# A change to a kernel

A Trainium2 kernel in raw Bass. Each change is traced through the code before it is run; then its result is given, and at the end why.

## The inputs

From the reference program:

~~~python
kernel_name = 'mk_gnn_preln_d4_gnn_r8_7b6047'
~~~

The reference program's inputs, by name, type and shape:

~~~text
x: float32 [6250, 128]
src: int32 [200000]
dst: int32 [200000]
edge_attr_20: float32 [200000, 20]
edge_type_64: int32 [200000]
edge_weight1: float32 [200000, 1]
L0_gnn_W1: float32 [128, 128]
L0_gnn_b1: float32 [128]
L0_gnn_W2: float32 [128, 128]
L0_gnn_b2: float32 [128]
L1_gnn_W_in: float32 [128, 128]
L1_gnn_W_f1: float32 [20, 128]
L1_gnn_b_f1: float32 [128]
L1_gnn_W_f2: float32 [128, 128]
L1_gnn_b_f2: float32 [128]
L1_gnn_W_o1: float32 [128, 128]
L1_gnn_b_o1: float32 [128]
L1_gnn_W_o2: float32 [128, 128]
L1_gnn_b_o2: float32 [128]
L2_gnn_Wl: float32 [128, 128]
L2_gnn_bl: float32 [128]
L2_gnn_Wr: float32 [128, 128]
L2_gnn_br: float32 [128]
L2_gnn_We: float32 [1, 128]
L2_gnn_att: float32 [128]
L2_gnn_bias_out: float32 [128]
L2_gnn_bn_gamma: float32 [128]
L2_gnn_bn_beta: float32 [128]
L3_gnn_rel_embed_weight: float32 [64, 128]
L3_gnn_W: float32 [128, 128]
~~~

## The kernel

This version passes the check below. Parts that the changes do not touch are left out, as marked.

~~~python
from contextlib import ExitStack
import concourse.bass as bass
from concourse import mybir
F32 = mybir.dt.float32
BF16 = mybir.dt.bfloat16
I32 = mybir.dt.int32
ALU = mybir.AluOpType
ACT = mybir.ActivationFunctionType
AX = mybir.AxisListType.X
P = 128
NODES = 6250
D = 128
EDGES = 200000
RBF = 20
NTYPE = 64
# ... lines 16 to 19 left out
KG = 4
GE = KG * P
U = 4
NG = (EDGES // GE + 1 + WIN + U - 1) // U * U
# ... lines 24 to 26 left out
EP = P * J
# ... lines 28 to 35 left out
BIG = 2.0 ** 100
# ... lines 37 to 44 left out
NGA = (EDGES // GE + 2 * U) // (2 * U) * (2 * U)
# ... lines 46 to 48 left out
class Since:
    def __init__(self):
        self.counts = {}
    def __call__(self, sem):
        return self.counts.get(sem.name, 0)
    def cleared(self, sems):
        for sem in sems:
            self.counts[sem.name] = 0
    def passed(self, n, *sems):
        for sem in sems:
            self.counts[sem.name] = self(sem) + n
def program(nc, x, src, dst, attr, etype, weight, W1, b1, W2, b2, W_in, W_f1, b_f1, W_f2, b_f2,
            W_o1, b_o1, W_o2, b_o2, Wl, bl, Wr, br, We, att, bias_out, bn_g, bn_b, rel, WT3, out):
    since = Since()
    top = ExitStack()
    def sb(stack, name, shape, dt=F32):
        return stack.enter_context(nc.sbuf_tensor(name, shape, dt))
    def pb(stack, name, shape, dt=F32):
        return stack.enter_context(nc.psum_tensor(name, shape, dt))
    def sem(name, stack=top):
# ... lines 69 to 71 left out
    with top:
# ... lines 73 to 77 left out
        wrows = dram("weight_rows", [9, 2 * EP], BF16)
# ... lines 79 to 85 left out
        pair_bases = dram("pair_bases", [2, 2, NL])
        softs = dram("soft_groups", [NGA + 1, P, GE])
        iota_b = sb(top, "iota_b", [P, P], BF16)
# ... lines 89 to 95 stand in the diff
        store = sb(top, "list_store", [P, 14 * NL])
        on_one = lambda i, n: store[0:1, i * NL:(i + n) * NL].bitcast(I32).rearrange("a (i g) -> a i g", i=n)
        on_all = lambda i: store[:, i * NL:(i + 1) * NL]
# ... lines 99 to 102 left out
        for name, w in dict(W1=W1, W2=W2, W_in=W_in, W_f2=W_f2, W_o1=W_o1, W_o2=W_o2, Wl=Wl, Wr=Wr,
                            WT3=WT3).items():
            weights[name] = sb(top, "w_" + name, [P, D]), w
        w_f1 = sb(top, "w_f1", [RBF, D])
        rows = {}
        for name, b in dict(b1=b1, b2=b2, b_o1=b_o1, b_o2=b_o2, bl=bl, br=br).items():
            rows[name] = sb(top, "row_" + name, [1, D]), b
        wide = {}
        for name, b in dict(b_f2=b_f2, We=We, att=att, bias_out=bias_out, bn_g=bn_g, bn_b=bn_b).items():
            wide[name] = sb(top, "wide_" + name, [P, D]), b
        bf1, bf2 = sb(top, "bf1", [P, 1]), sb(top, "bf2", [3, GE], BF16)
        rel2 = sb(top, "rel2", [P, 2 * D], BF16)
        part_id = sb(top, "part_id", [P, 2])
        staging, staging_t = sb(top, "staging", [P, TILES * D]), sb(top, "staging_t", [P, TILES * D])
        chain = sem("chain")
        linked = [0]
        def link(eng, ins):
            linked[0] += 1
            ins.then_inc(chain, 1)
            eng.wait_ge(chain, linked[0])
        k = Kit()
        k.nc, k.since, k.link, k.chain, k.linked, k.sem, k.sb, k.pb = nc, since, link, chain, linked, sem, sb, pb
        k.x, k.out = x, out
        k.src, k.dst, k.attr, k.etype, k.weight = src, dst, attr, etype, weight
        k.erec, k.eattr, k.esrc, k.epos, k.tpos, k.mrec, k.table3, k.table, k.lists, k.bases = erec, eattr, esrc, epos, tpos, mrec, table3, table, lists, bases
        k.iota_b, k.iota_f, k.half_less, k.ident, k.ident_b, k.own_b, k.far_b = iota_b, iota_f, half_less, ident, ident_b, own_b, far_b
        k.pair_lists, k.pair_bases, k.softs, k.wrows, k.gtable = pair_lists, pair_bases, softs, wrows, gtable
        k.before, k.ones, k.ones_b, k.glist, k.gbase = before, ones, ones_b, glist, gbase
        k.gsame = gsame
        k.plan, k.pbase, k.pfresh, k.store = plan, pbase, pfresh, store
        k.count, k.first = ([sb(top, f"{n}{o}", [P, WP]) for o in range(2)] for n in ("count", "first"))
        k.scans = [sb(top, f"scan{i}", [P, WP]) for i in range(2)]
        k.mixed, k.mixed_i = sb(top, "mixed", [P, 1]), sb(top, "mixed_i", [P, 1], I32)
        k.rel, k.W_f1, k.b_f1 = rel, W_f1, b_f1
        k.weights, k.rows, k.wide, k.w_f1, k.bf1, k.rel2, k.part_id = weights, rows, wide, w_f1, bf1, rel2, part_id
        k.bf2 = bf2
        k.banks = pb(top, "banks", [P, 8, 512])
        k.psum = [k.banks[:, i, :] for i in range(8)]
        k.staging, k.staging_t = staging, staging_t
        k.src_win = k.staging[:, :].bitcast(BF16)[:, 0:J]
        k.src_id, k.src_base = k.staging_t[:, 0:NG], k.staging_t[:, NG:2 * NG]
        k.attr_copied = sem("attr_copied")
        k.xs = sb(top, "xs", [P, WIN, D])
        k.hs = sb(top, "hs", [P, WIN, D])
        k.acc = sb(top, "acc", [P, WP, MW])
        k.near = sb(top, "near", [P, WP, 3 * D], BF16)
        k.stat = [sb(top, f"stat{i}", [P, WIN]) for i in range(2)]
        k.top, k.begun, k.loading = top, sem("begun"), sem("loading")
        k.stage = {n: sem(n) for n in (
            "rel_ready", "onehot_ready", "onehot_turned", "onehotT_ready", "summed", "added",
            "attr_turned", "attrT_ready", "hidden_ready", "size_ready", "exps_ready", "logs_ready", "positive_ready",
            "soft_ready",
            "filter_ready", "far_ready", "message_ready",
# ... lines 156 to 162 stand in the diff
            "normed", "shifted", "high", "freed", "row_made", "row_out")}
        k.moments = staging[:, 0:6 * WIN].rearrange("p (w m) -> p w m", m=6)
        k.loads_in, k.gathered = ([sem(f"{n}{u}") for u in range(2 * U)] for n in ("loads_in", "gathered"))
        k.valid, k.part_row = sb(top, "valid", [P, 1]), sb(top, "valid_i", [P, 1], I32)
        k.group_lists = GroupLists(k, top)
# ... lines 168 to 190 left out
def split3(nc, link, hi, mid, lo, source, rest):
    link(nc.vector.tensor_copy(hi, source))
    link(nc.vector.tensor_tensor(rest, source, hi, ALU.subtract))
    link(nc.vector.tensor_copy(mid, rest))
    link(nc.vector.tensor_tensor(rest, rest, mid, ALU.subtract))
    link(nc.vector.tensor_copy(lo, rest))
def pack_edges(k, kept):
    nc, link, sb = k.nc, k.link, k.sb
# ... lines 199 to 210 left out
    with ExitStack() as own:
# ... lines 212 to 220 left out
        pick = sb(own, "pick", [P, P], BF16)
# ... lines 222 to 262 left out
        with nc.Block() as block:
# ... lines 264 to 296 left out
            def _(pool):
# ... lines 298 to 300 left out
                pool.memset(k.ident[:, :], 0.0).then_inc(made, 1)
# ... lines 302 to 323 left out
            def _(act):
                for half in range(2):
                    act.dma_start(rel_f[half * NTYPE:(half + 1) * NTYPE, :], k.rel).then_inc(rel_in, 16)
# ... lines 327 to 352 left out
            def _(pe):
# ... lines 354 to 359 left out
                for w in range(WIN):
                    pe.wait_ge(counted, w + 1)
                    for i, c in enumerate(chunks):
                        last = nc.tensor.matmul(tally_ps[:, 0:c.stop - c.start], pick[:, 64 - w:128 - w], seen[w % 2][:, c],
# ... lines 364 to 370 left out
            def _(dve):
# ... lines 372 to 382 left out
                link(dve, nc.vector.tensor_copy(k.iota_f[:, :], iota_i[:, :]))
                nc.vector.tensor_scalar(k.half_less[:, :], k.iota_f[:, 0:WP + 1], -1.0, 0.5, ALU.mult, ALU.add)
                nc.vector.memset(k.ones_b[:, :], 1.0)
# ... lines 386 to 392 stand in the diff
                nc.vector.tensor_scalar(k.valid[:, :], k.valid[:, :], float(LAST), None, ALU.is_lt)
                nc.vector.memset(k.moved_count[:, :], 0.0)
                nc.vector.memset(own_count[:, :], 0.0)
                dve.wait_ge(rel_in, 32)
                split3(nc, lambda ins: link(dve, ins), rel_hi[:, :], rel_mid[:, :], rel_lo[:, :], rel_f[:, :], relr[:, :])
# ... lines 398 to 403 stand in the diff
                dve.wait_ge(packed, 1)
                link(dve, nc.vector.tensor_scalar(ends[1][:, :], ends[1][:, :], 7, None, ALU.logical_shift_right))
                nc.vector.tensor_copy(win[0][:, :], ends[1][:, :]).then_inc(windowed, 1)
                dve.wait_ge(windowed, 1)
                for i, (a, b) in enumerate(parts):
# ... lines 409 to 432 left out
                for i in range(NB):
# ... lines 434 to 438 left out
                    left = by_window(rest[:, i % 2, :], n)
# ... lines 440 to 442 left out
                    nc.vector.tensor_tensor(lo, left, mid, ALU.subtract).then_inc(row_made, 1)
# ... lines 444 to 468 left out
        ranked, pos_ready, pos_out, moved, src_back = (sem(n) for n in ("ranked", "pos_ready", "pos_out", "moved", "src_back"))
# ... lines 470 to 473 left out
        with nc.Block() as block:
# ... lines 475 to 513 left out
            def _(sp):
                with if_mixed(sp):
# ... lines 516 to 530 left out
                    sp.wait_ge(moved, 1)
# ... lines 532 to 542 left out
            def _(pool):
                with if_mixed(pool):
# ... lines 545 to 556 left out
                    pool.sem_inc(moved, 1)
# ... lines 558 to 575 left out
        sb = lambda name, shape, dt=F32: k.sb(own, "lists_" + name, shape, dt)
# ... lines 577 to 596 left out
        k, nc, link = self.k, self.k.nc, self.k.link
# ... lines 598 to 634 left out
        k, nc, link = self.k, self.k.nc, self.k.link
# ... lines 636 to 651 left out
TILES = 7
# ... lines 653 to 655 left out
def sum_nodes(k):
# ... lines 657 to 664 left out
    with ExitStack() as own:
        sb = lambda name, shape: k.sb(own, "sum_" + name, shape)
        total, total_t, hidden_t = (sb(n, [P, 2, 4 * D]) for n in ("total", "total_t", "hidden_t"))
# ... lines 668 to 670 left out
        with nc.Block() as block:
# ... lines 672 to 680 left out
            def _(dve):
                nc.vector.memset(xs[:, WIN - 1, :], 0.0).then_inc(zeroed, 1)
                for step in range(NB + 3):
                    if step < NB:
# ... lines 685 to 689 left out
                        dve.wait_ge(x_in[next((i for i, (v, n) in enumerate(x_parts) if w < n), 3)], moved_in + 16)
# ... lines 691 to 703 left out
            def _(act):
                act.wait_ge(lists_in, i_in + 32)
                for step in range(NB + 1):
                    if step < NB:
# ... lines 708 to 710 left out
                        nc.scalar.activation(total_t[:, step % 2, 0:n], turn_ps[step % 2][:, 0:n], ACT.Copy).then_inc(turned_sb, 1)
# ... lines 712 to 747 left out
def lift_messages(k, plus, minus):
# ... lines 749 to 753 left out
    with ExitStack() as own:
        total_t, col = k.sb(own, "lift_t", [P, 2, 4 * D]), k.sb(own, "lift_b", [P, 1])
        turn_ps, lift_ps = k.psum[0:2], k.psum[2:4]
        with nc.Block() as block:
# ... lines 758 to 777 left out
            def _(act):
                act.wait_ge(lists_in, i_in + 16)
                for step in range(NB + 1):
                    if step < NB:
# ... lines 782 to 784 left out
                        nc.scalar.activation(total_t[:, step % 2, 0:n], turn_ps[step % 2][:, 0:n], ACT.Copy).then_inc(turned_sb, 1)
# ... lines 786 to 850 left out
def fresh_rows(k, near_W, near_bias=None, table_W=None, table_bias=None, rows=None):
# ... lines 852 to 854 left out
    q0, n0, t0, c0, m0, f0, g0, e0, i0, w0, o0 = (k.since(k.node[x]) for x in names)
    NB, biases = len(BLOCKS), [b for b in (near_bias, table_bias) if b]
    with ExitStack() as own:
        sb = lambda name, shape, dt=F32: k.sb(own, f"{near_W}_{name}", shape, dt)
# ... lines 859 to 862 left out
        turn_ps, near_ps, table_ps = k.psum[0:2], k.psum[2:4], k.psum[4:6]
        spread = lambda b, n: wide[b][:, :].unsqueeze(1).to_broadcast([P, n, D])
        with nc.Block() as block:
# ... lines 866 to 879 left out
            def _(dve):
# ... lines 881 to 893 left out
                for step in range(NB + 1):
# ... lines 895 to 908 left out
                    if i >= 0:
# ... lines 910 to 912 left out
                        left = by_window(rest[:, b, :], n)
# ... lines 914 to 919 left out
            def _(act):
# ... lines 921 to 923 left out
                for step in range(NB + 2):
# ... lines 925 to 930 left out
                    if 0 <= i < NB:
# ... lines 932 to 934 left out
                        nc.scalar.activation(fresh_t[:, i % 2, 0:n], turn_ps[i % 2][:, 0:n], ACT.Copy).then_inc(turned_sb, 1)
                    i = step - 2
                    if i >= 0:
# ... lines 938 to 941 left out
                        nc.scalar.activation(k.near[:, w:w + n, 0:D], by_window(near_ps[i % 2], n), ACT.Copy).then_inc(high, 1)
            @block.tensor
            def _(pe):
                for step in range(NB + 1):
# ... lines 946 to 953 left out
                    if i >= 0:
                        n = BLOCKS[i][1]
                        pe.wait_ge(turned_sb, c0 + i + 1)
                        pe.wait_ge(freed, e0 + max(i - 1, 0))
# ... lines 958 to 983 left out
def clear(k):
    sems = [*k.stage.values(), *k.rows_in]
# ... lines 986 to 992 left out
class Counts:
    def __init__(self, eng):
        self.eng, self.kept = eng, {}
    def turn(self):
# ... lines 997 to 1003 left out
class Stages:
    def __init__(self, k, leads):
        self.sems = [k.stage[name] for name in leads]
# ... lines 1007 to 1012 left out
    def wait(self, eng, now, sem, g, a, behind=0):
# ... lines 1014 to 1019 left out
        for lead, stage, late in stages:
# ... lines 1021 to 1039 left out
def skewed(eng, *stages, counts=None, turn=U, total=NG, exact=False, first=None):
    most = max(lead for lead, _ in stages)
    for n in range(-most, 0):
        for lead, stage in stages:
            if n + lead >= 0:
                stage(0, n + lead)
    if first:
        first()
    whole = total - 2 * turn if exact else total
    with eng.Fori(0, whole, turn) as g:
        if counts:
            counts.turn()
        for u in range(turn):
            for lead, stage in stages:
                stage(g, u + lead)
    for n in range(whole, total):
        for lead, stage in stages:
            if n + lead < total:
                stage(0, n + lead)
def in_slot(u, lead):
    return len(range(u, NG + lead, U))
def per_slot(since, sems, each, lead):
    for u, sem in enumerate(sems):
# ... lines 1063 to 1081 left out
def sum_targets(k):
    nc = k.nc
    LOAD, SENT, FREE = 10, 3, 0
    FETCH, HOT, SUM, ADD = 6, 2, 1, 0
    TAKE, ATTR, HIDDEN, POSITIVE, SOFT, STORE = 10, 7, 6, 5, 1, 0
    S, H = 2 * U, U
# ... lines 1088 to 1093 left out
    wait, start = stages.wait, stages.start
    loads_in, gathered = k.loads_in, k.gathered
    s_load, s_gather = [k.since(x) for x in loads_in], [k.since(x) for x in gathered]
    with ExitStack() as own:
        sb = lambda name, shape, dt=F32: k.sb(own, "t_" + name, shape, dt)
# ... lines 1099 to 1124 left out
        def slot_count(now, g, a, each, base=0):
# ... lines 1126 to 1129 left out
        with nc.Block() as block:
            @block.sync
            def _(sp):
                now = Counts(sp)
                sp.sem_inc(freed, S)
                moved = sp.snap(sp.value_load(k.mixed_i[0:1, 0:1], min_val=0, max_val=1) * EP)
                def load(g, a):
# ... lines 1137 to 1147 left out
                def send(g, a):
                    sp.wait_ge(gathered[a % S], slot_count(now, g, a, 16 * KG, s_gather[a % S]))
                    sp.sem_inc(arrived, 1)
                def free(g, a):
# ... lines 1152 to 1159 left out
                for u in range(S):
                    sp.wait_ge(loads_in[u], s_load[u] + len(range(u, NGA, S)) * 16)
            @block.gpsimd
            def _(pool):
                now = Counts(pool)
                pool.iota(lists.gi_i[:, :], pattern=[[1, KG]], base=0, channel_multiplier=KG).then_inc(numbered, 1)
                def gather(g, a):
                    u = a % S
                    pool.wait_ge(loads_in[u], slot_count(now, g, a, 16, s_load[u]))
# ... lines 1169 to 1256 left out
            def _(act):
# ... lines 1258 to 1264 left out
                moved = act.snap(act.value_load(k.mixed_i[0:1, 0:1], min_val=0, max_val=1) * EP)
                def load(g, a):
                    wait(act, now, summed, g, a, S)
                    fetch(act, moved + (pair_group(act, k, 0, g + a) - 1) * GE, ends[:, a % S, :, :], ends_in[a % S])
                def keep(g, a):
# ... lines 1270 to 1274 left out
                    nc.scalar.activation(k.acc[:, w, 0:D], cur[:, a % U, :].unsqueeze(1), ACT.Copy).then_inc(kept, 1)
# ... lines 1276 to 1284 left out
                def turn_attr(g, a):
# ... lines 1286 to 1289 left out
                    nc.scalar.activation(attr_t[:, a % 2, :], attr_ps[a % 2], ACT.Copy).then_inc(attrT_ready, 1)
# ... lines 1291 to 1313 left out
                for u in range(U):
                    act.wait_ge(soft_out[u], 16 + 16 * (NGA // U))
# ... lines 1316 to 1318 left out
            def _(pe):
# ... lines 1320 to 1325 left out
                def total(g, a):
# ... lines 1327 to 1357 left out
def sum_messages(k):
    nc, o = k.nc, 1
    LOAD, HOT, SUM, ADD = 6, 2, 1, 0
    S, H = 2 * U, U
    stages = Stages(k, dict(onehot_ready=HOT, summed=SUM, added=ADD, kept=ADD))
    onehot_ready, summed, added, kept = stages.sems
    wait, start = stages.wait, stages.start
    loads_in, by_pool = k.loads_in, k.gathered
    s_load, s_pool = [k.since(x) for x in loads_in], [k.since(x) for x in by_pool]
    with ExitStack() as own:
# ... lines 1368 to 1370 left out
        with nc.Block() as block:
            @block.sync
            def _(sp):
                now = Counts(sp)
                def load(g, a):
                    if a % 2 == 0:
                        wait(sp, now, summed, g, a, S)
                        e0 = first_edge(sp, k, o, g + a)
                        sp.dma_start(rows[:, a % S, :, :].rearrange("p q c -> p (q c)"),
                                     k.mrec[bass.ds(e0, GE), :].rearrange("(p q) c -> p (q c)", q=KG)).then_inc(loads_in[a % S], 16)
                skewed(sp, (LOAD, load), counts=now, turn=S)
                for u in range(0, S, 2):
                    sp.wait_ge(loads_in[u], s_load[u] + len(range(u, NG + LOAD, S)) * 16)
            @block.gpsimd
            def _(pool):
                now = Counts(pool)
                def load(g, a):
                    if a % 2:
                        wait(pool, now, summed, g, a, S)
                        pool.sem_inc(k.begun, 1)
                        e0 = first_edge(pool, k, o, g + a)
                        pool.dma_start(rows[:, a % S, :, :].rearrange("p q c -> p (q c)"),
                                       k.mrec[bass.ds(e0, GE), :].rearrange("(p q) c -> p (q c)", q=KG)).then_inc(by_pool[a % S], 16)
                skewed(pool, (LOAD, load), counts=now, turn=S)
                for u in range(1, S, 2):
                    pool.wait_ge(by_pool[u], s_pool[u] + len(range(u, NG + LOAD, S)) * 16)
            @block.vector
            def _(dve):
# ... lines 1399 to 1402 left out
                def one_hot(g, a):
                    u = a % S
                    in_sem, since = (by_pool[u], s_pool[u]) if u % 2 else (loads_in[u], s_load[u])
# ... lines 1406 to 1420 left out
            def _(act):
                now = Counts(act)
                start(act, kept)
                def keep(g, a):
# ... lines 1425 to 1429 left out
                    nc.scalar.activation(k.acc[:, w, 0:D], cur[:, a % U, :].unsqueeze(1), ACT.Copy).then_inc(kept, 1)
                skewed(act, (ADD, keep), counts=now, turn=S)
            @block.tensor
            def _(pe):
                now = Counts(pe)
                start(pe, summed)
                def total(g, a):
# ... lines 1437 to 1446 left out
def filter_messages(k):
    nc = k.nc
    HOT, TURN, FILTER, MESSAGE = 5, 4, 1, 0
    LOAD, SENT, FREE, S = 7, 3, 0, 2 * U
# ... lines 1451 to 1453 left out
    wait, start = stages.wait, stages.start
    loads_in, scattered = k.loads_in, k.gathered
# ... lines 1456 to 1458 left out
    with ExitStack() as own:
        sb = lambda name, shape, dt=F32: k.sb(own, "f_" + name, shape, dt)
# ... lines 1461 to 1465 left out
        rest, split = sb("rest", [3, D]), [sb(f"b_{n}", [3, D], BF16) for n in ("hi", "mid", "lo")]
# ... lines 1467 to 1474 left out
        def slot_count(now, g, a, each, base=0):
            return now(g, base + each * (a // S + 1), each // S)
        with nc.Block() as block:
            @block.sync
            def _(sp):
# ... lines 1480 to 1486 left out
                def place(g, a):
# ... lines 1488 to 1490 left out
                    sp.dma_start(pos[:, u, :], k.epos[bass.ds((g + a) * GE, GE), :].rearrange("(p q) c -> p (q c)", q=KG))\
                        .then_inc(loads_in[u], 16)
# ... lines 1493 to 1497 left out
                def free(g, a):
# ... lines 1499 to 1505 left out
            def _(pool):
                now = Counts(pool)
                def scatter(g, a):
# ... lines 1509 to 1511 left out
                    pool.wait_ge(loads_in[u], slot_count(now, g, a, 16, s_load[u]))
# ... lines 1513 to 1520 left out
            def _(dve):
# ... lines 1522 to 1549 left out
                def message(g, a):
# ... lines 1551 to 1563 left out
                    for q in range(KG):
                        span = slice(q * D, (q + 1) * D)
# ... lines 1566 to 1578 left out
            def _(act):
                now = Counts(act)
                start(act, onehotT_ready)
                moved = act.snap(act.value_load(k.mixed_i[0:1, 0:1], min_val=0, max_val=1) * EP)
                def load(g, a):
# ... lines 1584 to 1591 left out
                def turn(g, a):
                    wait(act, now, onehot_turned, g, a)
                    nc.scalar.activation(hot_t[:, a % U, :], hot_ps, ACT.Copy).then_inc(onehotT_ready, 1)
                skewed(act, (TURN, turn), (LOAD, load), counts=now, turn=S)
                for u in range(S):
                    act.wait_ge(rows_in[u], 32 * len(range(u, NG + LOAD, S)))
# ... lines 1598 to 1612 left out
            def _(pe):
# ... lines 1614 to 1616 left out
                def turn(g, a):
# ... lines 1618 to 1622 left out
                def filters(g, a):
# ... lines 1624 to 1627 left out
                    for q in range(KG):
                        span = slice(q * P, (q + 1) * P)
                        for part in range(3):
                            last = nc.tensor.matmul(far_ps[b][:, span], hot_t[:, u, span], k.near[:, w, part * D:(part + 1) * D]
# ... lines 1632 to 1634 left out
                    nc.tensor.matmul(filter_ps[b], k.ones_b[0:3, :], k.bf2[:, :], start=True, stop=False, skip_group_check=True)
# ... lines 1636 to 1639 left out
                skewed(pe, (TURN, turn), (FILTER, filters), counts=now, turn=S)
    for u in range(S):
        k.since.passed(16 * len(range(u, LASTG + 1, S)), loads_in[u])
        k.since.passed(16 * KG * len(range(u, LASTG + 1, S)), scattered[u])
def near_rows(pe, k, o, g, ps, hot_t, ready, value, stop=True):
# ... lines 1645 to 1648 left out
        for part in range(3):
            last = nc.tensor.matmul(ps[:, q * D:(q + 1) * D], hot_t[:, q * P:(q + 1) * P], k.near[:, w, part * D:(part + 1) * D]
                                    .rearrange("p a d -> p (a d)"), start=part == 0, stop=stop and part == 2)
# ... lines 1652 to 1658 stand in the diff
                            in1=SCORE, scores=SCORE, joined=JOIN, rested=JOIN, parted=JOIN, parts_turned=JOIN, parts_taken=JOIN,
                            spread=MAX, group_max=MAX, exp_in=MAX,
                            carried=MAX, weighed=MAX, shrink=MAX, prob_turned=MAX, prob_ready=SUM, summed=SUM, added=ADD, kept=ADD))
    (cols_ready, keys_spread, keys_taken, onehotT_ready, near_ready, in1, scores, joined, rested, parted, parts_turned, parts_taken,
     spread, group_max, exp_in, carried, weighed, shrink, prob_turned, prob_ready, summed, added, kept) = stages.sems
    wait, start = stages.wait, stages.start
    records_in, rows_here, rows_free = (k.stage[n] for n in ("records_in", "rows_here", "rows_free"))
    We, att = k.wide["We"][0], k.wide["att"][0]
    base, fresh = k.pbase[o], k.pfresh[o]
    XW = D + 4
# ... lines 1669 to 1683 stand in the diff
        loads_in, gathered = k.loads_in, k.gathered
        near_ps, spread_ps, prob_ps, key_ps, sum_ps = k.psum[0:2], k.psum[2:4], k.psum[4], k.psum[5], k.psum[6:8]
        parts_ps = [ps[0:3 * KG, 2 * P:3 * P] for ps in sum_ps]
        top_half = lambda col: col.bitcast(BF16)[:, 1:2].to_broadcast([P, P])
        high = lambda t: t.bitcast(BF16)[:, 1:2 * KG:2]
        flat = lambda t: t.rearrange("p a c -> p (a c)")
        s_load, s_gather = [k.since(x) for x in loads_in], [k.since(x) for x in gathered]
        def slot_count(now, g, a, each, base=0):
            return now(g, base + each * (a // S + 1), each // S)
        with nc.Block() as block:
            @block.sync
            def _(sp):
                now = Counts(sp)
                sp.sem_inc(rows_free, S)
                moved = sp.snap(sp.value_load(k.mixed_i[0:1, 0:1], min_val=0, max_val=1) * EP)
                def load(g, a):
                    u = a % S
# ... lines 1701 to 1707 stand in the diff
                def send(g, a):
                    sp.wait_ge(gathered[a % S], slot_count(now, g, a, 16 * KG, s_gather[a % S]))
                    sp.sem_inc(rows_here, 1)
# ... lines 1711 to 1717 stand in the diff
                def gather(g, a):
                    u = a % S
                    pool.wait_ge(loads_in[u], slot_count(now, g, a, 32, s_load[u]))
                    pool.wait_ge(rows_free, now(g, a + 1))
# ... lines 1722 to 1726 left out
                            .then_inc(gathered[u], 16)
                skewed(pool, (SENT, gather), counts=now, turn=S, total=NGA, exact=True)
            @block.vector
# ... lines 1730 to 1747 stand in the diff
                link(nc.vector.memset(cur[:, :, D + 1:D + 2], -LOW))
                start(dve, cols_ready, onehotT_ready, in1, scores, joined, rested, parted, group_max, exp_in, added)
                def columns(g, a):
                    group = pair_group(dve, k, o, g + a)
                    dve.wait_ge(records_in, in_order(group))
# ... lines 1753 to 1760 left out
                def meet(g, a):
# ... lines 1762 to 1764 left out
                    dve.wait_ge(rows_here, in_order(group))
# ... lines 1766 to 1768 left out
                    met = near_ps[b].rearrange("p (q d) -> p q d", d=D)
# ... lines 1770 to 1777 left out
                def join(g, a):
                    b = a % 2
                    wait(dve, now, scores, g, a)
                    wait(dve, now, parts_turned, g, a, 2)
                    nc.vector.tensor_tensor(score[:, b, 0, :], raw[:, b, :], line[:, b, :], ALU.add).then_inc(joined, 1)
                def rest(g, a):
                    b = a % 2
                    wait(dve, now, joined, g, a)
                    nc.vector.tensor_tensor(score[:, b, 1, :], score[:, b, 0, :], high(score[:, b, 0, :]), ALU.subtract).then_inc(rested, 1)
                def last_rest(g, a):
                    b = a % 2
                    wait(dve, now, rested, g, a)
                    nc.vector.tensor_tensor(score[:, b, 2, :], score[:, b, 1, :], high(score[:, b, 1, :]), ALU.subtract).then_inc(parted, 1)
                def node_max(g, a):
# ... lines 1792 to 1797 left out
                    nc.vector.tensor_reduce(gmax[:, :], spread_ps[b], AX, ALU.max).then_inc(group_max, 1)
# ... lines 1799 to 1808 left out
                skewed(dve, (JOIN, join), (SCORE, meet), (JOIN, rest), (HOT, one_hots), (JOIN, last_rest), (MAX, node_max),
                       (ADD, add), (COLS, columns), (SCORE, score_edges), counts=now, turn=S)
            @block.scalar
            def _(act):
                now = Counts(act)
                start(act, keys_taken, parts_taken, carried, weighed, shrink, prob_ready, kept)
                def take_prob(g, a):
                    b = a % 2
                    wait(act, now, prob_turned, g, a)
                    wait(act, now, summed, g, a, 2)
                    nc.scalar.activation(prob[:, b, :], prob_ps, ACT.Copy).then_inc(prob_ready, 1)
                def take_parts(g, a):
# ... lines 1821 to 1827 stand in the diff
                    wait(act, now, shrink, g, a, U)
                    nc.scalar.activation(before[:, u:u + 1], cur[:, (u - 1) % U, D + 1:D + 2], ACT.Identity,
                                         bias=fresh[:, bass.ds(g + a, 1)]).then_inc(carried, 1)
                def take_keys(g, a):
                    wait(act, now, keys_spread, g, a)
                    wait(act, now, onehotT_ready, g, a, 2)
                    nc.scalar.activation(keys[:, a % 2, :], key_ps, ACT.Copy).then_inc(keys_taken, 1)
                def weigh(g, a):
                    u, b = a % U, a % 2
                    wait(act, now, exp_in, g, a)
                    nc.scalar.activation(prob_t[:, b, :], spread_ps[b], ACT.Exp, bias=cur[:, u, D + 1:D + 2]).then_inc(weighed, 1)
# ... lines 1839 to 1842 left out
                def keep(g, a):
# ... lines 1844 to 1848 left out
                    nc.scalar.activation(k.acc[:, w, 0:D + 2], cur[:, a % U, 0:D + 2].unsqueeze(1), ACT.Copy).then_inc(kept, 1)
                skewed(act, (SUM, take_prob), (MAX, carry), (KEYS, take_keys), (MAX, weigh), (JOIN, take_parts), (ADD, keep),
                       counts=now, turn=S)
            @block.tensor
            def _(pe):
                now = Counts(pe)
                start(pe, keys_spread, near_ready, parts_turned, spread, prob_turned, summed)
# ... lines 1856 to 1863 left out
                def rows_near(g, a):
# ... lines 1865 to 1869 left out
                    for q in range(KG):
                        span = near_ps[b][:, q * D:(q + 1) * D]
                        for i in range(3):
                            nc.tensor.matmul(span, hot_t[:, h, q * P:(q + 1) * P], flat(k.near[:, w, i * D:(i + 1) * D]), start=i == 0, stop=False)
                        last = nc.tensor.matmul(span, flat(weight[:, slot, q:GE:KG]), term[:, :], start=False, stop=True)
                    last.then_inc(near_ready, 1)
                def turn_parts(g, a):
                    b = a % 2
                    wait(pe, now, parted, g, a)
                    wait(pe, now, parts_taken, g, a, 2)
                    columns = score[:, b, :, :].rearrange("p i q -> p (i q)").bitcast(BF16)[:, 1:6 * KG:2]
# ... lines 1881 to 1887 stand in the diff
                    for q in range(KG):
                        last = nc.tensor.matmul(spread_ps[b][:, q * P:(q + 1) * P], pick[:, q, :], parts_t[:, b, :],
                                                start=False, stop=q == KG - 1, skip_group_check=True)
                    last.then_inc(spread, 1)
                def turn_prob(g, a):
                    b = a % 2
                    wait(pe, now, weighed, g, a)
                    for q in range(KG):
                        last = nc.tensor.transpose(prob_ps[:, q * P:(q + 1) * P], prob_t[:, b, q * P:(q + 1) * P], k.ident[:, :])
# ... lines 1897 to 1906 left out
                skewed(pe, (MAX, spreads), (SUM, sums), (KEYS, spread_keys), (NEAR, rows_near), (JOIN, turn_parts), (MAX, turn_prob),
                       counts=now, turn=S)
    for u in range(S):
        k.since.passed(32 * len(range(u, NGA, S)), loads_in[u])
        k.since.passed(16 * KG * len(range(u, NGA, S)), gathered[u])
def relation(k):
    nc, o = k.nc, 1
    LOAD, HERE, SENT, FREE = 8, 7, 3, 0
    COLS, KEYS, HOT, NEAR, SCORE, MAX, WEIGH, ADD = 7, 6, 5, 4, 3, 2, 1, 0
    S, H = 2 * U, 4
# ... lines 1917 to 1921 left out
    wait, start = stages.wait, stages.start
    records_in, rows_here, rows_free = (k.stage[n] for n in ("records_in", "rows_here", "rows_free"))
    base, fresh = k.pbase[o], k.pfresh[o]
    XW = D + 4
    with ExitStack() as own:
        sb = lambda name, shape, dt=F32: k.sb(own, "r_" + name, shape, dt)
        rows, keys = sb("rows", [P, S, KG, MW - M_SRC], I32), sb("keys", [P, 2, 2, GE], BF16)
        rel, hide, kind = sb("rel", [P, S, KG]), sb("hide", [P, S, KG]), sb("kind", [P, S, KG])
        hot_t, kind_t = sb("hot_t", [P, H, GE], BF16), sb("kind_t", [P, H, GE], BF16)
        far = sb("far", [P, S, KG, XW])
        work, raw, score, peak = sb("work", [P, KG, D]), sb("raw", [P, KG]), sb("score", [P, S, KG]), sb("peak", [P, S])
        gmax, before, factor = sb("gmax", [P, 1]), sb("before", [P, S]), sb("factor", [P, S])
        prob, share = sb("prob", [P, S, KG]), sb("share", [P, 2, KG, P])
        cur = sb("cur", [P, S, XW])
        loads_in, gathered = k.loads_in, k.gathered
        near_ps, sum_ps, peak_ps, key_ps = k.psum[0:2], k.psum[2:4], k.psum[4:6], k.banks[:, 6:8, :]
# ... lines 1938 to 1940 left out
        def slot_count(now, g, a, each, base=0):
            return now(g, base + each * (a // S + 1), each // S)
        with nc.Block() as block:
            @block.sync
            def _(sp):
                now = Counts(sp)
                sp.sem_inc(rows_free, S)
                def load(g, a):
                    u = a % S
                    sp.dma_start(rows[:, u, :, :],
                                 k.mrec[bass.ds((g + a) * GE, GE), M_SRC:MW].bitcast(I32).rearrange("(p q) c -> p q c", q=KG))\
                        .then_inc(loads_in[u], 16)
                def here(g, a):
                    sp.wait_ge(loads_in[a % S], slot_count(now, g, a, 16, s_load[a % S]))
                    sp.sem_inc(records_in, 1)
                def send(g, a):
                    sp.wait_ge(gathered[a % S], slot_count(now, g, a, 16 * KG, s_gather[a % S]))
                    sp.sem_inc(rows_here, 1)
                def free(g, a):
                    sp.wait_ge(summed, pairs_until(sp, k, o, g + a))
                    sp.sem_inc(rows_free, 1)
                skewed(sp, (FREE, free), (LOAD, load), (HERE, here), (SENT, send), counts=now, turn=S, total=NGA, exact=True)
            @block.gpsimd
            def _(pool):
                now = Counts(pool)
                def gather(g, a):
                    u = a % S
                    pool.wait_ge(loads_in[u], slot_count(now, g, a, 16, s_load[u]))
                    pool.wait_ge(rows_free, now(g, a + 1))
# ... lines 1970 to 1977 left out
            def _(dve):
# ... lines 1979 to 1983 left out
                def columns(g, a):
                    u, f = a % S, bass.ds(g + a, 1)
                    group = pair_group(dve, k, o, g + a)
                    dve.wait_ge(records_in, in_order(group))
# ... lines 1988 to 1998 left out
                def score_edges(g, a):
# ... lines 2000 to 2002 left out
                    dve.wait_ge(rows_here, in_order(group))
# ... lines 2004 to 2043 left out
                skewed(dve, (HOT, one_hots), (ADD, add), (WEIGH, weigh), (SCORE, score_edges), (MAX, running_max), (COLS, columns),
                       counts=now, turn=S)
            @block.scalar
            def _(act):
                now = Counts(act)
                start(act, keys_taken, edge_term, weighed, shrink, kept)
                def take_keys(g, a):
                    wait(act, now, keys_spread, g, a)
                    wait(act, now, onehotT_ready, g, a, 2)
                    nc.scalar.activation(keys[:, a % 2, :, :], key_ps, ACT.Copy).then_inc(keys_taken, 1)
                def terms(g, a):
                    b = a % 2
                    wait(act, now, near_ready, g, a)
                    nc.scalar.activation(near_ps[b], near_ps[b], ACT.Tanh).then_inc(edge_term, 1)
# ... lines 2058 to 2065 left out
                def keep(g, a):
# ... lines 2067 to 2071 left out
                    nc.scalar.activation(k.acc[:, w, 0:D + 2], cur[:, a % S, 0:D + 2].unsqueeze(1), ACT.Copy).then_inc(kept, 1)
                skewed(act, (KEYS, take_keys), (NEAR, terms), (MAX, exps), (ADD, keep), counts=now, turn=S)
            @block.tensor
            def _(pe):
                now = Counts(pe)
                start(pe, keys_spread, near_ready, spread, summed)
                def spread_keys(g, a):
# ... lines 2079 to 2081 left out
                    for i, col in enumerate((rel, kind)):
# ... lines 2083 to 2086 left out
                def near(g, a):
# ... lines 2088 to 2091 left out
                    for q in range(KG):
                        span = slice(q * P, (q + 1) * P)
                        for part in range(3):
# ... lines 2095 to 2101 stand in the diff
                    u = a % S
                    wait(pe, now, scores, g, a)
                    wait(pe, now, group_max, g, a, 2)
                    nc.tensor.matmul(peak_ps[a % 2][:, 0:P], peak[:, u:u + 1].to_broadcast([P, P]), k.ident[:, :],
# ... lines 2106 to 2115 left out
                skewed(pe, (MAX, spreads), (KEYS, spread_keys), (NEAR, near), (WEIGH, sums), counts=now, turn=S)
def normalize_nodes(k):
# ... lines 2118 to 2128 left out
    with ExitStack() as own:
        mean, scale, square = k.sb(own, "bn_mean", [P, D]), k.sb(own, "bn_scale", [P, D]), k.sb(own, "bn_square", [P, 2, 4 * D])
        over = k.stat[0]
        with nc.Block() as block:
# ... lines 2133 to 2178 left out
            def _(act):
                for i in range(NB):
# ... lines 2181 to 2185 left out
                    else:
                        last.then_inc(sized, 1)
                        act.wait_ge(sized, z + 1)
                        nc.scalar.activation(hs[:, w, :], hs[:, w, :], ACT.Copy, scale=k.valid[:, :]).then_inc(bent, 1)
# ... lines 2190 to 2217 left out
def plain_rows(k):
# ... lines 2219 to 2222 left out
    with ExitStack() as own:
        mean2, gap, var, root, shift = (k.sb(own, "plain_" + n, [P, WIN]) for n in ("mean2", "gap", "var", "root", "shift"))
        rest = k.sb(own, "plain_rest", [P, 2, 4 * D])
        with nc.Block() as block:
# ... lines 2227 to 2235 left out
            def _(dve):
# ... lines 2237 to 2245 left out
                for i in range(NB):
                    w, n = BLOCKS[i]
                    hi, mid, lo = (k.near[:, w:w + n, p * D:(p + 1) * D] for p in range(3))
                    left = by_window(rest[:, i % 2, :], n)
# ... lines 2250 to 2272 left out
def relation_nodes(k):
# ... lines 2274 to 2278 left out
    with ExitStack() as own:
        col, row, top = k.sb(own, "top_col", [P, 1]), k.sb(own, "top_row", [1, 1]), k.sb(own, "top_all", [P, 1])
        turn_sb, low = k.sb(own, "turn_sb", [P, 2, 4 * D]), k.sb(own, "low", [P, 2, 4 * D])
        turn_ps, out_ps = k.psum[2:4], k.psum[4:6]
        with nc.Block() as block:
            @block.vector
            def _(dve):
# ... lines 2286 to 2291 left out
                nc.vector.tensor_scalar(stat[0][:, :], stat[0][:, :], top[:, :], 0.0, ALU.add, ALU.min).then_inc(rooted, 1)
# ... lines 2293 to 2314 left out
            def _(act):
                act.wait_ge(rooted, q + 3)
                nc.scalar.activation(stat[0][:, :], stat[0][:, :], ACT.Exp).then_inc(rooted, 1)
                for step in range(NB + 1):
                    if step < NB:
# ... lines 2320 to 2322 left out
                        nc.scalar.activation(turn_sb[:, step % 2, 0:n], turn_ps[step % 2][:, 0:n], ACT.Copy).then_inc(turned_sb, 1)
                    i = step - 1
                    if i >= 0:
# ... lines 2326 to 2328 left out
                        nc.scalar.activation(low[:, i % 2, 0:n], out_ps[i % 2][:, 0:n], ACT.Copy, scale=0.2).then_inc(bent, 1)
            @block.tensor
            def _(pe):
                pe.wait_ge(rooted, q + 1)
                nc.tensor.transpose(k.psum[0][0:1, 0:P], col[:, :], k.ident[:, :]).then_inc(based, 1)
# ... lines 2334 to 2385 left out
~~~

## The check

Each version is built for the chip and then run in the instruction-level simulator with its race detector on. The run must end, and the outputs must be finite and agree with the reference within bounds. A version can fail by a data race, a semaphore race, a deadlock, NaN or inf, wrong values, a read of memory that it has not written, or a refusal by the build. The simulator fills memory that was never written with NaN and refuses most reads of bytes that still belong to an earlier tile.

## Change 1, to the kernel above

~~~diff
--- before.py
+++ after.py
@@ -89,7 +89,7 @@
         iota_f, half_less = sb(top, "iota_f", [P, P]), sb(top, "half_less", [P, WP + 1])
         ident = sb(top, "ident", [P, P])
         ident_b = sb(top, "ident_b", [P, P], BF16)
-        own_b, far_b = sb(top, "own_b", [P, P], BF16), sb(top, "far_b", [1, P], BF16)
+        own_b, far_b = sb(top, "own_b", [P, P], BF16), sb(top, "far_b", [P, P], BF16)
         before = sb(top, "before", [P, P])
         ones = sb(top, "ones", [P, P])
         ones_b = sb(top, "ones_b", [P, P], BF16)
@@ -156,7 +156,7 @@
             "edge_term", "near_ready", "in1", "in2", "in3", "edge_dot", "scores", "spread", "group_max", "kept",
             "cols_ready", "carried", "leaned", "keys_spread", "keys_taken", "masked",
             "exp_in", "weighed", "shrink", "prob_turned", "prob_ready",
-            "records_in", "rows_here", "rows_free", "joined", "rested", "parted", "parts_turned", "parts_taken")}
+            "records_in", "rows_here", "rows_free", "weights_zeroed", "joined", "rested", "parted", "parts_turned", "parts_taken")}
         k.rows_in = [sem(f"rows_in{u}") for u in range(U)]
         k.node = {n: sem("node_" + n) for n in (
             "staged", "turned", "turned_sb", "lifted", "bent", "sized", "multiplied", "based", "renewed", "lists_in", "rooted",
@@ -386,7 +386,7 @@
                 nc.vector.memset(k.ones[:, :], 1.0).then_inc(cast, 1)
                 nc.vector.tensor_copy(k.ident_b[:, :], k.ident[:, :]).then_inc(cast, 1)
                 nc.vector.tensor_scalar(k.own_b[:, :], k.ident[:, :], BIG, None, ALU.mult)
-                nc.vector.memset(k.far_b[:, :], -BIG)
+                nc.vector.memset(k.far_b[:, :], -BIG / P)
                 link(dve, nc.vector.memset(pick[:, :], 0.0))
                 nc.vector.memset(pick[:, 64:65], 1.0)
                 link(dve, nc.vector.tensor_copy(k.valid[:, :], k.part_row[:, :]))
@@ -398,6 +398,7 @@
                 nc.vector.tensor_copy(k.rel2[0:NTYPE, 0:D], rel_hi[0:NTYPE, :])
                 nc.vector.tensor_copy(k.rel2[NTYPE:P, 0:D], rel_mid[NTYPE:P, :])
                 nc.vector.tensor_copy(k.rel2[0:NTYPE, D:2 * D], rel_lo[0:NTYPE, :])
+                nc.vector.memset(k.rel2[NTYPE:P, D:2 * D], 0.0)
                 nc.vector.tensor_copy(k.part_id[:, 0:1], part_i[:, :])
                 link(dve, nc.vector.tensor_scalar(part_i[:, :], part_i[:, :], NTYPE - 1, None, ALU.bitwise_and))
                 nc.vector.tensor_copy(k.part_id[:, 1:2], part_i[:, :])
@@ -1652,7 +1653,7 @@
     return last
 def gat_edges(k):
     nc, o = k.nc, 0
-    LOAD, HERE, SENT, FREE = 8, 7, 3, 0
+    LOAD, WEIGHT, HERE, SENT, FREE = 8, 7, 6, 3, 0
     COLS, KEYS, HOT, NEAR, SCORE, JOIN, MAX, SUM, ADD = 8, 7, 6, 5, 4, 3, 2, 1, 0
     S, H = 2 * U, 2 * U
     stages = Stages(k, dict(cols_ready=COLS, keys_spread=KEYS, keys_taken=KEYS, onehotT_ready=HOT, near_ready=NEAR,
@@ -1669,15 +1670,15 @@
     with ExitStack() as own:
         sb = lambda name, shape, dt=F32: k.sb(own, "a_" + name, shape, dt)
         rows, rel = sb("rows", [P, S, KG, RW]), sb("rel", [P, S, KG])
-        weight = sb("weight", [9, S, GE], BF16)
+        weight = sb("weight", [P, S, GE], BF16)
         keys, hot_t = sb("keys", [P, 2, GE], BF16), sb("hot_t", [P, H, GE], BF16)
         far = sb("far", [P, S, KG, XW])
         spare = k.store[:, 10 * NL:14 * NL]
         work, prob_t = (spare[:, i:i + n * GE].rearrange("p (b c) -> p b c", b=b) for i, n, b in ((0, 1, KG), (GE, 2, 2)))
-        att8, term, left, *split = (k.staging_t[0:p, i * D:(i + 1) * D] for i, p in enumerate((P, 9, 9, 9, 9, 9)))
+        att8, term, left, *split = (k.staging_t[0:p, i * D:(i + 1) * D] for i, p in enumerate((P,) * 6))
         term, split, even = term.bitcast(BF16)[:, 0:D], [t.bitcast(BF16)[:, 0:D] for t in split], sb("even", [P, 1])
         raw, line, score = sb("raw", [P, 2, KG]), sb("line", [P, 2, KG]), sb("score", [P, 2, 3, KG])
-        pick, parts_t, which = sb("pick", [3 * KG, KG, P], BF16), sb("parts_t", [3 * KG, 2, P], BF16), sb("which", [16, KG])
+        pick, parts_t, which = sb("pick", [P, KG, P], BF16), sb("parts_t", [P, 2, P], BF16), sb("which", [P, KG])
         gmax, before, bounded, factor = sb("gmax", [P, 1]), sb("before", [P, U]), sb("bounded", [P, U]), sb("factor", [P, U])
         cur = k.staging[:, 0:U * XW].rearrange("p (u c) -> p u c", u=U)
         prob = sb("prob", [P, 2, GE])
@@ -1701,7 +1702,11 @@
                     e0 = moved + (g + a) * GE
                     sp.dma_start(rows[:, u, :, :].rearrange("p q c -> p (q c)"),
                                  k.erec[bass.ds(e0, GE), :].rearrange("(p q) c -> p (q c)", q=KG)).then_inc(loads_in[u], 16)
-                    sp.dma_start(weight[:, u, :], k.wrows[:, bass.ds(e0, GE)]).then_inc(loads_in[u], 16)
+                def weigh_in(g, a):
+                    if isinstance(g, int) and a == 0:
+                        sp.wait_ge(k.stage["weights_zeroed"], 1)
+                    u = a % S
+                    sp.dma_start(weight[0:9, u, :], k.wrows[:, bass.ds(moved + (g + a) * GE, GE)]).then_inc(loads_in[u], 16)
                 def here(g, a):
                     sp.wait_ge(loads_in[a % S], slot_count(now, g, a, 32, s_load[a % S]))
                     sp.sem_inc(records_in, 1)
@@ -1711,7 +1716,7 @@
                 def free(g, a):
                     sp.wait_ge(summed, pairs_until(sp, k, o, g + a))
                     sp.sem_inc(rows_free, 1)
-                skewed(sp, (FREE, free), (LOAD, load), (HERE, here), (SENT, send), counts=now, turn=S, total=NGA, exact=True)
+                skewed(sp, (FREE, free), (LOAD, load), (WEIGHT, weigh_in), (HERE, here), (SENT, send), counts=now, turn=S, total=NGA, exact=True)
             @block.gpsimd
             def _(pool):
                 now = Counts(pool)
@@ -1730,18 +1735,20 @@
             def _(dve):
                 now = Counts(dve)
                 link = lambda ins: k.link(dve, ins)
-                link(nc.vector.tensor_tensor(which[:, :], k.ident[0:16, 0:KG], k.ident[0:16, KG:2 * KG], ALU.add))
-                link(nc.vector.tensor_tensor(which[:, :], which[:, :], k.ident[0:16, 2 * KG:3 * KG], ALU.add))
+                nc.vector.memset(weight[:, :, :], 0.0).then_inc(k.stage["weights_zeroed"], 1)
+                nc.vector.memset(parts_t[:, :, :], 0.0)
+                link(nc.vector.tensor_tensor(which[:, :], k.ident[:, 0:KG], k.ident[:, KG:2 * KG], ALU.add))
+                link(nc.vector.tensor_tensor(which[:, :], which[:, :], k.ident[:, 2 * KG:3 * KG], ALU.add))
                 for q in range(KG):
-                    nc.vector.tensor_scalar(pick[:, q, :], k.ones_b[0:3 * KG, :], which[0:3 * KG, q:q + 1], None, ALU.mult)
-                split3(nc, link, split[0][:, :], split[1][:, :], split[2][:, :], We[0:9, :], left[:, :])
+                    nc.vector.tensor_scalar(pick[:, q, :], k.ones_b[:, :], which[:, q:q + 1], None, ALU.mult)
+                split3(nc, link, split[0][:, :], split[1][:, :], split[2][:, :], We[:, :], left[:, :])
                 nc.vector.tensor_scalar(att8[:, :], att[:, :], 0.8, None, ALU.mult)
                 nc.vector.scalar_tensor_tensor(work[:, 0, :], We[:, :], 0.2, att[:, :], ALU.mult, ALU.mult, accum_out=even[:, :])
-                link(nc.vector.tensor_tensor(which[0:9, 0:3], k.ident[0:9, 0:9:3], k.ident[0:9, 1:9:3], ALU.add))
-                link(nc.vector.tensor_tensor(which[0:9, 0:3], which[0:9, 0:3], k.ident[0:9, 2:9:3], ALU.add))
-                link(nc.vector.tensor_scalar(term[:, :], split[0][:, :], which[0:9, 0:1], None, ALU.mult))
+                link(nc.vector.tensor_tensor(which[:, 0:3], k.ident[:, 0:9:3], k.ident[:, 1:9:3], ALU.add))
+                link(nc.vector.tensor_tensor(which[:, 0:3], which[:, 0:3], k.ident[:, 2:9:3], ALU.add))
+                link(nc.vector.tensor_scalar(term[:, :], split[0][:, :], which[:, 0:1], None, ALU.mult))
                 for i in (1, 2):
-                    link(nc.vector.scalar_tensor_tensor(term[:, :], split[i][:, :], which[0:9, i:i + 1], term[:, :], ALU.mult, ALU.add))
+                    link(nc.vector.scalar_tensor_tensor(term[:, :], split[i][:, :], which[:, i:i + 1], term[:, :], ALU.mult, ALU.add))
                 link(nc.vector.memset(k.acc[:, :, :], 0.0))
                 link(nc.vector.memset(k.acc[:, :, D + 1:D + 2], -LOW))
                 link(nc.vector.memset(cur[:, :, :], 0.0))
@@ -1821,7 +1828,7 @@
                     b = a % 2
                     wait(act, now, parts_turned, g, a)
                     wait(act, now, spread, g, a, 2)
-                    nc.scalar.activation(parts_t[:, b, :], parts_ps[b], ACT.Copy).then_inc(parts_taken, 1)
+                    nc.scalar.activation(parts_t[0:3 * KG, b, :], parts_ps[b], ACT.Copy).then_inc(parts_taken, 1)
                 def carry(g, a):
                     u = a % U
                     wait(act, now, exp_in, g, a, 1)
@@ -1881,7 +1888,7 @@
                     nc.tensor.matmul(parts_ps[b], columns, k.ident_b[:, :], start=True, stop=True).then_inc(parts_turned, 1)
                 def spreads(g, a):
                     b = a % 2
-                    nc.tensor.matmul(spread_ps[b], k.far_b[:, :], k.ones_b[0:1, 0:1].to_broadcast([1, GE]), start=True, stop=False,
+                    nc.tensor.matmul(spread_ps[b], k.far_b[:, :], k.ones_b[:, 0:1].to_broadcast([P, GE]), start=True, stop=False,
                                      skip_group_check=True)
                     nc.tensor.matmul(spread_ps[b], k.own_b[:, :], hot_t[:, a % H, :], start=False, stop=False, skip_group_check=True)
                     wait(pe, now, parts_taken, g, a)
@@ -2095,7 +2102,7 @@
                             nc.tensor.matmul(near_ps[b][:, span], hot_t[:, h, span], k.near[:, w, part * D:(part + 1) * D]
                                              .rearrange("p a d -> p (a d)"), start=part == 0, stop=False)
                         nc.tensor.matmul(near_ps[b][:, span], kind_t[:, h, span], k.rel2[:, 0:D], start=False, stop=False)
-                        last = nc.tensor.matmul(near_ps[b][:, span], kind_t[0:NTYPE, h, span], k.rel2[0:NTYPE, D:2 * D],
+                        last = nc.tensor.matmul(near_ps[b][:, span], kind_t[:, h, span], k.rel2[:, D:2 * D],
                                                 start=False, stop=True)
                     last.then_inc(near_ready, 1)
                 def spreads(g, a):
~~~

### Trace

1. Hunks in order.
 - `far_b` becomes `[P, P]` BF16.
 - `k.stage` gains `weights_zeroed`.
 - `far_b` is filled with `-BIG / P`.
 - `k.rel2[NTYPE:P, D:2 * D]` gets a zero memset.
 - `gat_edges` leads become LOAD 8, WEIGHT 7, HERE 6.
 - `weight`, `pick`, `parts_t`, `which` and the five narrow `staging_t` slices grow to P partitions.
 - The weight DMA moves from `load` into `weigh_in`, with a wait on `weights_zeroed` and destination `weight[0:9, u, :]`; `skewed` gets the stage.
 - DVE gets memsets of `weight` and `parts_t`, and its setup runs over P partitions.
 - `take_parts` writes `parts_t[0:3 * KG, b, :]`.
 - The `far_b` matmul and relation's last `rel2` matmul contract over 128 rows.

2. `far_b` value. BIG = 2^100 and P = 2^7, so each row holds -2^93, exact in BF16. `k.ones_b[:, 0:1].to_broadcast([P, GE])` is 1.0 on every row, since `nc.vector.memset(k.ones_b[:, :], 1.0)` fills the whole tensor. The product sums 128 copies of -2^93; every partial sum is a multiple m·2^93 with m ≤ 128, exact in fp32 in any order, giving -2^100. The next matmul adds `own_b` = 2^100 at hot positions, so those return to exactly 0 before the scores are added. The output is [128, 512] fp32, one bank. Both operands are SBUF with 128 rows. Closed by the exactness.

3. Space. A tensor of fewer partitions reserves its bytes on all 128, so `far_b` stays at 256 bytes per partition, `weight` at 8·512·2 = 8192, `pick` at 1024, `parts_t` at 512, `which` at 16. Nothing grows.

4. `staging_t` slices. Six slices of D = 128 end at column 768, below TILES·D = 896. Do the wider rows destroy something live? Those contents could therefore not be whole afterwards. Every slice is written before read: `split3` writes hi, then rest (`left`), mid, lo; `tensor_scalar` writes `term` before the two accumulating forms read it.

5. `which`, `pick`, `term` on the added rows. `which[:, 0:4]` is ident columns 0:4 + 4:8 + 8:12, zero for rows 12 to 127, so `pick` is zero there. Rows 0 to 11 keep their values. Then `k.ident[:, 0:9:3]`, `1:9:3` and `2:9:3` (columns 0,3,6 / 1,4,7 / 2,5,8) are three wide and zero for rows 9 up, so `term` is finite zero there, provided `We` is finite on all rows. `We` was already read whole in `work[:, 0, :], We[:, :], 0.2, att[:, :]`, with the result accumulated for all partitions. All inputs start at partition 0, so the Trainium skill's hang over two SBUF inputs in different quadrants is not met.

6. `parts_t`. Rows 12 to 127 are read by `spreads` and written only by `memset(parts_t, 0.0)`. ACT writes rows 0:12. Is ACT after the memset? `take_parts` waits `parts_turned`; PE raises that after waiting `parted`; DVE raises `parted` in `last_rest`, many linked setup instructions later. The memset has no link of its own, but the following linked `tensor_tensor` makes DVE wait for `chain`; the skill says VectorE is strict FIFO and that the next op does not start until the pipe empties (the first setup ops all start in one quadrant). Closed. Zero times zero contributes nothing.

7. `weight` memset against the DMA. Prologue: n = -8 runs `load(0, 0)`; n = -7 runs `load(0, 1)`, then `weigh_in(0, 0)`, where `isinstance(g, int) and a == 0` holds, so SP waits `weights_zeroed` >= 1. Later weight DMAs follow on the same SP program, so all eight slots are issued after the completed memset. The memset is DVE's first instruction after `link` is defined and waits on nothing from SP. No cycle. In the loop a starts at 7, and in the tail a is large, so the wait occurs once. The semaphore belongs to `k.stage.values()`, which `clear` lists. Rows 9 to 127 stay zero; PE reads them only after DVE-raised signals later than the memset.

8. Semaphore `loads_in[u]`. Slot 0: rows DMA +16 at n = -8, weight DMA +16 at n = -7, `here(0)` waits 32 at n = -6. Next use of slot 0: rows for group 8 at iteration 0, weights for group 8 at iteration 1, `here(8)` waits 64 at iteration 2. Group 8's first increment follows `free(0)`, hence the summing of group 0, hence `gather(0)` on Pool, whose wait of 32 has passed. The wait of 32 needs both DMAs. Each slot still gets 32 per group, as `k.since.passed(32 * ...)` counts. Slot reuse for weights: group n+7 at iteration n, where the previous user n-1 was freed one iteration earlier. No overwrite.

9. Does HERE = 6 close a cycle? `here(G)` now runs at SP iteration G-6, after `free(G-6)`, so it needs the pairs of group G-6 summed. DVE asks for it in `columns(p+8)` at its iteration p. Reading `pairs_until` as the pairs through that group, and with at least one pair per group, groups G-5 to G hold at least six pairs ending no earlier than p+8's group, so the last pair of G-6 is at most p+2. Is `summed(p+2)` reachable before `columns(p+8)`?
 DVE order at iteration p: join(p+3), meet, rest, one_hots, last_rest(p+3), node_max(p+2), add(p), then columns. So `parted(p+3)` and the maxima for p+2 are already raised. ACT weighs p+2 and takes parts p+3 in iteration p; PE does turn_parts(p+3) and turn_prob(p+2) in iteration p; ACT's take_prob(p+2) opens iteration p+1; PE's iteration p+1 runs spreads(p+3), then sums(p+2). PE's `spread_keys(p+7)` needs columns of iteration p-1 only. So it is reachable, with no slack left.

10. Start and the intermediate SP work. `here(6)` is at iteration 0 after `free(0)`; DVE asks for group 6 at n = -2, after `node_max(0)` in the same pass, which fits. Between the two frees SP also runs `send(group(p)+4)` at iteration group(p)+1, needing a gather whose records and `rows_free` (initially S = 8) are earlier. `meet` relations are unchanged, since SENT = 3. The body of `pairs_until` is left out, so the exact margin rests on that reading. Tail: `n + lead < total` gives each group both DMAs and one `here`.

11. `rel2`. Rows 64 to 127, columns D:2D are now zeroed by DVE on partitions 64 up, in `pack_edges`, a block before relation. `kind_t` is `[P, H, GE]` and already read whole by the preceding matmul with `k.rel2[:, 0:D]`. The added rows multiply finite one-hots by zero. Closed.

12. Weighing. No definite fault is found. The riskiest places are the tightened `here` lead, closed by `node_max` standing before `columns` in DVE's list, and the DMA into freshly zeroed `weight`, closed by `sp.wait_ge(k.stage["weights_zeroed"], 1)`. What remains is the unseen `pairs_until`, where a later count would mean a hang. The forecast is that the version passes.

Verdict before the run: it passes the check (chance of passing: 86 in 100).

### Result

The version passed the check. It also gave the right result on a Trainium2 chip.

## Why change 1 passed

A near version failed with a data race:

~~~text
RaceCondition: Single-core race (core 0)
READ(a_score) without proper synchronization with prior op WRITE(a_score) which is DVE instruction #10831, but this READ is only synchronized with DVE instructions through #10828.
Prior Instruction I-18511 : DVE TensorTensor wait:S[joined]>=14 out=[dt.float32@a_score_set+4:[[24, 128], [1, 4]]] in=[dt.float32@a_score_set:[[24, 128], [1, 4]], dt.bfloat16@a_score_set+1:[[48, 128], [2, 4]]] op=AluOpType.subtract  update:S[rested]++1
[cut]
~~~

From that version to this one:

~~~diff
--- before.py
+++ after.py
@@ -157,5 +157,5 @@
             "cols_ready", "carried", "leaned", "keys_spread", "keys_taken", "masked",
             "exp_in", "weighed", "shrink", "prob_turned", "prob_ready",
-            "records_in", "rows_here", "rows_free", "joined", "rested", "parted", "parts_turned", "parts_taken")}
+            "records_in", "rows_here", "rows_free", "weights_zeroed", "joined", "rested", "parted", "parts_turned", "parts_taken")}
         k.rows_in = [sem(f"rows_in{u}") for u in range(U)]
         k.node = {n: sem("node_" + n) for n in (
@@ -1705,5 +1705,5 @@
                 def weigh_in(g, a):
                     if isinstance(g, int) and a == 0:
-                        sp.wait_ge(rested, 1)
+                        sp.wait_ge(k.stage["weights_zeroed"], 1)
                     u = a % S
                     sp.dma_start(weight[0:9, u, :], k.wrows[:, bass.ds(moved + (g + a) * GE, GE)]).then_inc(loads_in[u], 16)
@@ -1736,5 +1736,5 @@
                 now = Counts(dve)
                 link = lambda ins: k.link(dve, ins)
-                nc.vector.memset(weight[:, :, :], 0.0).then_inc(rested, 1)
+                nc.vector.memset(weight[:, :, :], 0.0).then_inc(k.stage["weights_zeroed"], 1)
                 nc.vector.memset(parts_t[:, :, :], 0.0)
                 link(nc.vector.tensor_tensor(which[:, :], k.ident[:, 0:KG], k.ident[:, KG:2 * KG], ALU.add))
~~~

The change could most easily have broken at the zeroing of `weight`: DVE clears all 128 rows while SP's DMAs fill rows 0 to 8. SP reaches `weigh_in(0, 0)` at n = -7, where `sp.wait_ge(k.stage["weights_zeroed"], 1)` holds it. Every later weight DMA follows in SP's program, so none is issued before the memset completes. DVE issues that memset before any wait on SP, so no cycle forms.

The near version signalled the memset with `rested`. That semaphore already counts the `rest` subtractions, and `last_rest` trusts it through `wait(dve, now, rested, g, a)`. One foreign increment puts every such wait one count low: the wait for a pair is met without that pair's subtract.

The message fits. Prior instruction I-18511 writes `a_score_set+4`, the second part of `score`, and ends in `update:S[rested]++1`. A read of `a_score` is synchronized only through #10828, short of #10831. The reader is not named; it is likely `last_rest`, reading `score[:, b, 1, :]`.

The deciding rule comes from the code: a counted wait holds only if its value includes every increment that can come before the one it waits for. A Trainium skill page adds that the VectorE drain does not make a same-engine read-after-write safe. In this version `weights_zeroed` has one increment and one waiter, and `rested` keeps its count.

The trace in hindsight. The forecast was right. Step 7 decided it, by following the memset's single increment to SP's first weight DMA; step 8 recounts the two increments of 16 that meet the wait of 32. One ground in step 6 is false: it says the next VectorE op waits for the pipe to empty and cites that the setup ops start in one quadrant, but ops that start in the same quadrant are not held and may start earlier, and the drain is no visibility fence. Its conclusion on `parts_t` still stands, since the path through `parted` and `parts_turned` synchronizes ACT with DVE instructions far later than the memset. Steps 9 and 10 rest on the left-out body of `pairs_until` and on left-out waits in `sums`; their arithmetic recounts, with the last pair of group G-6 at p+2 at the latest. The pass settles the doubt about a hang from HERE = 6 for the simulated inputs, and the chip's right result settles it for that run. What the trace lacked is the reason the memset does not signal through `rested`, which the near version shows.

To carry over. When an added one-off instruction signals through a semaphore, check whether that semaphore already carries a per-iteration count. One extra increment lets every later counted wait pass one step early.
